# A change to a kernel

A Trainium2 kernel in Tile. Each change is traced through the code before it is run; then its result is given, and at the end why.

## The inputs

From the reference program:

~~~python
kernel_name = 'mk_adj_ffn_d2_adj_256_08e486'
~~~

The reference program's inputs, by name, type and shape:

~~~text
x: float32 [4096, 256]
adj: int32 [4096, 4096]
L0_gnn_W: float32 [4, 256, 64]
L0_gnn_a1: float32 [4, 64]
L0_gnn_a2: float32 [4, 64]
L0_ffn_ln_w: float32 [256]
L0_ffn_ln_b: float32 [256]
L0_ffn_W: float32 [256, 256]
L0_ffn_b: float32 [256]
L1_gnn_t: float32 []
L1_gnn_W1: float32 [4, 256, 64]
L1_gnn_a1: float32 [4, 128]
L1_gnn_W2: float32 [4, 256, 64]
L1_gnn_a2: float32 [4, 128]
L1_ffn_router_w1: float32 [256, 128]
L1_ffn_router_b1: float32 [128]
L1_ffn_router_w2: float32 [128, 6]
L1_ffn_router_b2: float32 [6]
L1_ffn_expert_w1: float32 [6, 256, 256]
L1_ffn_expert_b1: float32 [6, 256]
L1_ffn_expert_w2: float32 [6, 256, 256]
L1_ffn_expert_b2: float32 [6, 256]
L1_ffn_expert_w3: float32 [6, 256, 256]
L1_ffn_expert_b3: float32 [6, 256]
~~~

## The kernel

This version passes the check below. Parts that the changes do not touch are left out, as marked.

~~~python
import functools
import math
from contextlib import ExitStack
import concourse.bass as bass
import concourse.tile as tile
from concourse import mybir
from concourse.masks import make_identity
from concourse._compat import with_exitstack
F32 = mybir.dt.float32
BF16 = mybir.dt.bfloat16
F16 = mybir.dt.float16
I32 = mybir.dt.int32
AF = mybir.ActivationFunctionType
OP = mybir.AluOpType
AX = mybir.AxisListType
PSUM = bass.MemoryType.PSUM
DRAM = bass.MemoryType.DRAM
P = 128
C = 256
KC = C // P
H = 4
D = C // H
E = 6
G = 4
EPS = 1e-5
LEAK = 0.2
FFN_STEPS = 30
DV = D + 1
BIG = 2.0**60
SCALE = 2.0**-4
LOW = 2.0**11
TINY = 1e-30
def bcast_rows(ap, n=P):
    return bass.AP(tensor=ap.tensor, offset=ap.offset, ap=[[0, n]] + [list(x) for x in ap.ap])
@with_exitstack
def gnn_ffn_kernel(ctx: ExitStack, tc: tile.TileContext, a: dict, out: bass.AP):
    nc = tc.nc
    x, adj = a["x"], a["adj"]
    N = x.shape[0]
    NT = N // P
    NG = NT // G
    GR = G * P
    NJ = NT // 2
    const = ctx.enter_context(tc.tile_pool(name="const", bufs=1))
    keep = ctx.enter_context(tc.tile_pool(name="keep", bufs=1))
    stream = ctx.enter_context(tc.tile_pool(name="stream", bufs=4))
    dram = ctx.enter_context(tc.tile_pool(name="dram", bufs=1, space=DRAM))
    ident = const.tile([P, P], F32, name="ident")
    make_identity(nc, ident)
    ident16 = const.tile([P, P], BF16, name="ident16")
    nc.gpsimd.tensor_copy(ident16, ident)
    mone = const.tile([P, 1], F32, name="mone")
    nc.gpsimd.memset(mone, -1.0)
    ones = const.tile([2 * H, P], F32, name="ones")
    nc.gpsimd.memset(ones, 1.0)
    lnscale = const.tile([P, 1], F32, name="lnscale")
    nc.gpsimd.memset(lnscale, math.log(SCALE * LOW))
    mhalf = const.tile([P, G], F32, name="mhalf")
    nc.gpsimd.memset(mhalf, -0.5)
    edges = dram.tile([NT, P, N], BF16, name="edges")
    fd = dram.tile([2 * H, N], F32, name="fd")
    x1d = dram.tile([N, C], F32, name="x1d")
    x2d = dram.tile([N, C], F32, name="x2d")
    h1d = dram.tile([N, C], F32, name="h1d")
    x3d = dram.tile([N, C], F32, name="x3d")
    def rows_of(t, g):
        return t[g * GR : (g + 1) * GR, :].rearrange("(r p) c -> p r c", p=P)
    ahead = {}
    def rows_in():
        return stream.tile([P, G * C], F32, name="rows")
    def load_ahead(src, g, view=rows_of):
        t = rows_in().rearrange("p (r c) -> p r c", c=C)
        nc.sync.dma_start(t, view(src, g))
        ahead[g] = t
    def over_std(pool, src):
        st = pool.tile([P, G, 6], F32, name="ln_st")
        mv = pool.tile([P, G, 2], F32, name="ln_mv")
        for r in range(G):
            nc.vector.bn_stats(st[:, r, :], src[:, r, :])
        for r in range(G):
            nc.vector.bn_aggr(mv[:, r, :], st[:, r, :])
        rstd = pool.tile([P, G], F32, name="ln_rstd")
        nc.vector.tensor_scalar(rstd, mv[:, :, 1], EPS, None, op0=OP.add)
        nc.gpsimd.tensor_tensor(rstd, rstd, mhalf, OP.pow)
        return rstd, mv
    def transposed(psum, src, name="tp"):
        ps = psum.tile([P, KC, GR], F32, name=name)
        for k in range(KC):
            for r in range(G):
                nc.tensor.transpose(ps[:, k, r * P : (r + 1) * P], src[:, r, k * P : (k + 1) * P], ident)
        return ps
    def turned(q):
        return q % 8 in (1, 4, 6)
    sign = const.tile([P, NT], F32, name="sign")
    nc.gpsimd.memset(sign, 1.0)
    for q in range(NJ):
        if turned(q):
            nc.gpsimd.memset(sign[:, 2 * q : 2 * q + 2], -1.0)
    mean = const.tile([P, P], F32, name="mean")
    nc.gpsimd.memset(mean, 1.0 / C)
    def weights(tag, W, a_src, a_dst, norm):
        w = keep.tile([P, KC, C + 2 * H], F32, name=f"{tag}_w")
        def load(pool):
            for k in range(KC):
                nc.scalar.dma_start(
                    w[:, k, :C].rearrange("p (h o) -> p h o", h=H),
                    W[:, k * P : (k + 1) * P, :].rearrange("h p o -> p h o"),
                )
            ab = pool.tile([P, 2, H, D], F32, name=f"{tag}_ab")
            nc.scalar.dma_start(ab[:, 0], bcast_rows(a_src))
            nc.scalar.dma_start(ab[:, 1], bcast_rows(a_dst))
            return ab
        def make(pool, small_ps, ab):
            prod = pool.tile([P, 2, H, D], F32, name="prod")
            for k in range(KC):
                wk = w[:, k, :C].rearrange("p (h o) -> p h o", h=H)
                for s in range(2):
                    nc.vector.tensor_tensor(prod[:, s], wk, ab[:, s], OP.mult)
                nc.vector.tensor_reduce(
                    w[:, k, C:].rearrange("p (s h) -> p s h", s=2), prod, axis=AX.X, op=OP.add
                )
            if norm:
                pt = small_ps()[:, : C + 2 * H]
                for k in range(KC):
                    nc.tensor.matmul(pt, mean, w[:, k, :], start=(k == 0), stop=(k == KC - 1))
                for k in range(KC):
                    nc.vector.tensor_tensor(w[:, k, :], w[:, k, :], pt, OP.subtract)
        return w, (load, make)
    def attention(tag, src, norm, w, others, chunks, first, finish, following):
        starts = [sum(chunks[:c]) for c in range(len(chunks))]
        CM = max(chunks)
        with ExitStack() as scope:
            lay = scope.enter_context(tc.tile_pool(name=f"{tag}_lay", bufs=1))
            vals = lay.tile([P, NT, H, 2, 2, DV], F16, name="vals")
            r = lay.tile([P, NT, H], F32, name="r")
            f2b = lay.tile([P, NT, H], F32, name="f2b")
            hs = lay.tile([P, 1, H, DV], F32, name="hs")
            mask = scope.enter_context(tc.tile_pool(name=f"{tag}_mask", bufs=4))
            fpool = scope.enter_context(tc.tile_pool(name=f"{tag}_f", bufs=2))
            end = None if first else scope.enter_context(tc.tile_pool(name=f"{tag}_end", bufs=1))
            masks, arow, f1b = {}, {}, {}
            def load_f1(c, h):
                n0, w = starts[c] * P, chunks[c] * P
                f1b[c, h] = fpool.tile([P, CM * P], F32, name="f1b")
                nc.sync.dma_start(f1b[c, h][:, :w], bcast_rows(fd[h, n0 : n0 + w]))
            def load_mask(c, g):
                n0, w = starts[c] * P, chunks[c] * P
                m = masks[c, g] = mask.tile([P, 8, CM * P], BF16, name="m")
                nc.sync.dma_start(
                    m[:, :, :w], edges[g * 8 : (g + 1) * 8, :, n0 : n0 + w].rearrange("j p n -> p j n")
                )
            def load_rows(c, j):
                nt = chunks[c]
                arow[c, j] = rows_in().bitcast(BF16).rearrange("p (t n) -> p t n", n=2 * P)
                nc.gpsimd.dma_start(
                    arow[c, j][:, :nt, :],
                    adj[starts[c] * P : (starts[c] + nt) * P, j * P : (j + 2) * P].rearrange("(t p) n -> p t n", p=P),
                )
            def turn(pool, c, j):
                nt = chunks[c]
                tp = pool.tile([P, 8 * P], BF16, name="tp_m")
                for t in range(nt):
                    nc.tensor.transpose(
                        tp[:, t * P : (t + 1) * P], arow[c, j - j % 2][:, t, (j % 2) * P : (j % 2 + 1) * P], ident16
                    )
                return tp
            def to_mask(dst, tp, c, j):
                w = chunks[c] * P
                if turned(j // 2):
                    nc.vector.tensor_scalar(dst[:, :w], tp[:, :w], 0.0, -1.0, op0=OP.is_le, op1=OP.add)
                else:
                    nc.vector.tensor_scalar(dst[:, :w], tp[:, :w], 0.0, None, op0=OP.is_gt)
            def first_masks(pool, j):
                g = j // 8
                if j % 8 == 0:
                    masks[0, g] = mask.tile([P, 8, CM * P], BF16, name="m")
                for jj in (j, j + 1):
                    to_mask(masks[0, g][:, jj % 8, :], turn(pool, 0, jj), 0, jj)
                if j % 8 == 6:
                    w = chunks[0] * P
                    nc.sync.dma_start(
                        edges[g * 8 : (g + 1) * 8, :, :w].rearrange("j p n -> p j n"), masks[0, g][:, :, :w]
                    )
            with ExitStack() as ps:
                prep = ps.enter_context(tc.tile_pool(name=f"{tag}_prep", bufs=1))
                work = ps.enter_context(tc.tile_pool(name=f"{tag}_pw", bufs=2))
                ps_t = ps.enter_context(tc.tile_pool(name=f"{tag}_ppt", bufs=1, space=PSUM))
                ps_s = ps.enter_context(tc.tile_pool(name=f"{tag}_pps", bufs=1, space=PSUM))
                ps_h = ps.enter_context(tc.tile_pool(name=f"{tag}_pph", bufs=1, space=PSUM))
                ps_m = ps.enter_context(tc.tile_pool(name=f"{tag}_ppm", bufs=1, space=PSUM))
                xs = prep.tile([P, KC, NG], F32, name="xs")
                fs = prep.tile([P, NT, 2 * H], F32, name="fs")
                mb = prep.tile([P, 1, H], F32, name="mb")
                rows, xTs, halves, stds = {}, {}, {}, {}
                def small_ps():
                    return ps_s.tile([P, 512], F32, name="sp")
                def load(g):
                    if g in ahead:
                        rows[g] = ahead.pop(g)
                    elif first:
                        rows[g] = work.tile([P, G, C], F32, name="t", bufs=3)
                        nc.sync.dma_start(rows[g], rows_of(src, g))
                    else:
                        load_ahead(src, g)
                        rows[g] = ahead.pop(g)
                def columns(g):
                    n = rows[g]
                    if norm:
                        stds[g] = over_std(work, n)[0]
                    pt = transposed(ps_t, n)
                    xT = xTs[g] = work.tile([P, KC, GR], F32, name="xT")
                    if norm:
                        nc.scalar.copy(xT, pt)
                    else:
                        for k in range(KC):
                            nc.scalar.activation(
                                xT[:, k, :], pt[:, k, :], AF.Identity, accum_out=xs[:, k, g : g + 1]
                            )
                def greatest():
                    fm = prep.tile([P, 2 * H], F32, name="fm")
                    nc.vector.tensor_reduce(fm, fs[:, :G, :].rearrange("p t s -> p s t"), axis=AX.X, op=OP.max)
                    pt = small_ps()
                    nc.tensor.transpose(pt[: 2 * H, :P], fm, ident)
                    fx = prep.tile([2 * H, 1], F32, name="fx")
                    nc.vector.tensor_reduce(fx, pt[: 2 * H, :P], axis=AX.X, op=OP.max)
                    dm = prep.tile([2 * H, 2 * H], F32, name="dm")
                    nc.vector.tensor_scalar(dm, ident[: 2 * H, : 2 * H], fx, None, op0=OP.mult)
                    pt = small_ps()
                    nc.tensor.matmul(pt[:, : 2 * H], ones, dm, start=True, stop=True)
                    nc.vector.tensor_copy(mb[:, 0, :], pt[:, H : 2 * H])
                def products(g):
                    xT = xTs.pop(g)
                    phs = []
                    for i in range(G):
                        if i % 2 == 0:
                            phs.append(ps_h.tile([P, 2, 512], F32, name=f"ph{i // 2}"))
                        for k in range(KC):
                            nc.tensor.matmul(
                                phs[-1][:, i % 2, : C + 2 * H],
                                xT[:, k, i * P : (i + 1) * P],
# ... lines 241 to 245 left out
                    for i, ph in enumerate(phs):
                        t = g * G + 2 * i
                        f = ph[:, :, C : C + 2 * H]
                        if norm:
# ... lines 250 to 252 left out
                            )
                        else:
                            nc.vector.tensor_copy(fs[:, t : t + 2, :], f)
                    if g == 0:
                        greatest()
                    gm = work.tile([P, G, H], F32, name="gm")
                    nc.vector.tensor_tensor(gm, fs[:, at, H:], mb.to_broadcast([P, G, H]), OP.subtract)
                    bd = work.tile([P, 2, G, H], F32, name="bd")
# ... lines 261 to 265 left out
                    nc.tensor.transpose(
                        pt[: G * 2 * H, :P], fs[:, at, :].rearrange("p t s -> p (t s)"), ident
                    )
                    n = rows.pop(g)
                    if norm:
                        for k in range(KC):
                            for i in range(G):
                                nc.tensor.matmul(
                                    pt[:, P + k : P + k + 1],
                                    n[:, i, k * P : (k + 1) * P],
# ... lines 276 to 280 left out
                    rt = work.tile([G * 2 * H, P], F32, name="rt")
                    nc.scalar.copy(rt, pt[: G * 2 * H, :P])
                    nc.sync.dma_start(
                        fd[:, g * GR : (g + 1) * GR].rearrange("s (t p) -> t s p", p=P), rt
                    )
                    if (g + 1) * G == -(-chunks[0] // G) * G:
                        load_f1(0, 0)
                    b = bd
                    if norm:
                        b = work.tile([P, 2, G, H], F32, name="b")
                        nc.gpsimd.tensor_tensor(
                            b, bd, stds.pop(g)[:, None, :, None].to_broadcast([P, 2, G, H]), OP.mult
                        )
                    return phs, bd, b
                def upper(g, phs, bd, b):
                    at = slice(g * G, (g + 1) * G)
                    vs = []
                    for part in range(2):
                        v = halves[g, part] = work.tile([P, G, H, DV], F32, name="v", bufs=4)
                        nc.gpsimd.tensor_copy(v[:, :, :, D : D + 1], bd[:, part, :, :, None])
                        vs.append(v)
                    for i, ph in enumerate(phs):
                        for part in range(2):
                            nc.vector.tensor_tensor(
                                vs[part][:, 2 * i : 2 * i + 2, :, :D],
                                ph[:, :, :C].rearrange("p i (h o) -> p i h o", h=H),
                                b[:, part, 2 * i : 2 * i + 2, :, None].to_broadcast([P, 2, H, D]),
                                OP.mult,
                            )
                    for part in range(2):
                        nc.scalar.activation(vals[:, at, :, part, 0, :], vs[part], AF.Copy, scale=1.0 / LOW)
                def lower(g):
                    at = slice(g * G, (g + 1) * G)
                    for part in range(2):
                        nc.vector.scalar_tensor_tensor(
                            vals[:, at, :, part, 1, :].rearrange("p t h c -> p (t h) c"),
                            vals[:, at, :, part, 0, :].rearrange("p t h c -> p (t h) c"),
                            -LOW,
                            halves.pop((g, part)).rearrange("p t h c -> p (t h) c"),
                            op0=OP.mult,
                            op1=OP.add,
                        )
                if first:
                    for j in range(0, 6, 2):
                        load_rows(0, j)
                load(0)
                load(1)
                if not first:
                    load_mask(0, 0)
                made_masks = 0
                late = [functools.partial(make, prep, small_ps, get(prep)) for get, make in others]
                if late:
                    late.pop(0)()
                for g in range(NG + 2):
                    if g + 2 < NG:
# ... lines 336 to 346 left out
                    if first:
                        for _ in range(2 if g in (1, 2, 3, 4, 5, 6) else 1):
                            if made_masks < NT:
                                first_masks(ps_m, made_masks)
                                if made_masks + 6 < NT:
                                    load_rows(0, made_masks + 6)
                                made_masks += 2
                    elif g in (2, 4, 6):
                        load_mask(0, g // 2)
                    if g in (3, 5) and late:
                        late.pop(0)()
                if first:
                    assert made_masks == NT
                nc.vector.tensor_tensor(r, fs[:, :, :H], mb.to_broadcast([P, NT, H]), OP.add)
                nc.scalar.activation(r, r, AF.Exp, scale=1.0 - LEAK)
                xt = prep.tile([P, KC], F32, name="xt")
                nc.vector.tensor_reduce(xt, xs, axis=AX.X, op=OP.add)
                xsb = prep.tile([P, KC, P], F32, name="xsb")
                nc.gpsimd.tensor_copy(xsb, xt[:, :, None].to_broadcast([P, KC, P]))
                pt = small_ps()
                for k in range(KC):
                    nc.tensor.matmul(pt[:, :C], xsb[:, k, :], w[:, k, :C], start=(k == 0), stop=(k == KC - 1))
                nc.scalar.activation(
                    hs[:, 0, :, :D], pt[:, :C].rearrange("p (h o) -> p h o", h=H), AF.Copy, scale=TINY
                )
                nc.gpsimd.memset(hs[:, 0, :, D : D + 1], TINY * N)
            if first:
                end = scope.enter_context(tc.tile_pool(name=f"{tag}_end", bufs=1))
                made = scope.enter_context(tc.tile_pool(name=f"{tag}_made", bufs=2))
            work = scope.enter_context(tc.tile_pool(name=f"{tag}_work", bufs=2))
            ps_o = scope.enter_context(tc.tile_pool(name=f"{tag}_pso", bufs=1, space=PSUM))
            ps_m = scope.enter_context(tc.tile_pool(name=f"{tag}_psm", bufs=1, space=PSUM)) if first else None
            units = [(c, h, q) for c in range(len(chunks)) for h in range(H) for q in range(NJ)]
            steps, accs = {}, {}
            def step_of(c, h, q):
                w = chunks[c] * P
                st = steps[c, h, q] = work.tile([P, 2, CM * P], BF16, name="st", bufs=3)
                for s in range(2):
                    nc.scalar.activation(
                        st[:, s, :w], f1b[c, h][:, :w], AF.Relu, bias=f2b[:, 2 * q + s, h : h + 1], scale=BIG
                    )
            def sums(c, h):
                u = end.tile([P, CM, 2, DV], F32, name="u")
                for i0, n, acc in accs.pop((c, h)):
                    both = acc[:, :n, : 4 * DV].rearrange("p i (b s c) -> p i b s c", b=2, s=2)
                    lo = end.tile([P, 4, 2, DV], F32, name="lo", bufs=2)
                    nc.scalar.activation(lo[:, :n], both[:, :, :, 1, :], AF.Copy, scale=1.0 / LOW)
                    nc.vector.tensor_tensor(u[:, i0 : i0 + n], both[:, :, :, 0, :], lo[:, :n], OP.add)
                return u
            def close(c, h, u):
                nt, t0 = chunks[c], starts[c]
                v = u[:, :, 0, :]
                nc.vector.tensor_tensor(
                    v[:, :nt], v[:, :nt], r[:, t0 : t0 + nt, h : h + 1].to_broadcast([P, nt, DV]), OP.mult
                )
                nc.vector.tensor_tensor(v[:, :nt], v[:, :nt], u[:, :nt, 1, :], OP.add)
                yield
                nc.vector.tensor_tensor(v[:, :nt], v[:, :nt], hs[:, :, h, :].to_broadcast([P, nt, DV]), OP.add)
                z = end.tile([P, CM, 1], F32, name="z", bufs=2)
                nc.vector.reciprocal(z[:, :nt], v[:, :nt, D : D + 1])
                o = v[:, :, :D]
                nc.vector.tensor_tensor(o[:, :nt], v[:, :nt, :D], z[:, :nt].to_broadcast([P, nt, D]), OP.mult)
                e = end.tile([P, CM, D], F32, name="e")
                nc.scalar.activation(e[:, :nt], o[:, :nt], AF.Exp)
                yield
                finish(t0, nt, h, o[:, :nt], e[:, :nt], end)
            todo = []
            def make(c):
                n0, w = starts[c] * P, chunks[c] * P
                load_rows(c, 0)
                load_rows(c, 2)
                for j in range(NT):
                    if j % 2 == 0:
                        st = made.tile([P, 2, CM * P], BF16, name="ms")
                        if j + 4 < NT:
                            load_rows(c, j + 4)
                    tp = turn(ps_m, c, j)
                    yield
                    to_mask(st[:, j % 2, :], tp, c, j)
                    if j % 2 == 1:
                        nc.sync.dma_start(
                            edges[j - 1 : j + 1, :, n0 : n0 + w].rearrange("j p n -> p j n"), st[:, :, :w]
                        )
                    if j < NT - 4:
                        yield
            step_of(*units[0])
            closing, making = None, None
            for at, (c, h, q) in enumerate(units):
                nt, w = chunks[c], chunks[c] * P
                if q == 0 and h == 0 and first and c + 1 < len(chunks):
                    making = make(c + 1)
                if q == 4 and at + NJ < len(units):
                    load_f1(*units[at + NJ - 4][:2])
                if at + 1 < len(units):
                    step_of(*units[at + 1])
                m = masks[c, q // 4][:, 2 * (q % 4) : 2 * (q % 4) + 2, :w]
                st = steps.pop((c, h, q))
                m1 = work.tile([P, 2, CM * P], BF16, name="m1", bufs=3)
                nc.vector.tensor_tensor(
                    m1[:, :, :w], st[:, :, :w], m, OP.logical_and if turned(q) else OP.min
                )
                if not turned(q):
                    m2 = work.tile([P, 2, CM * P], BF16, name="m2")
                    nc.vector.tensor_tensor(m2[:, :, :w], m, m1[:, :, :w], OP.subtract)
                if making is not None:
                    next(making, None)
                if q == 0:
                    if at:
                        pc, ph_ = units[at - 1][:2]
                        closing = close(pc, ph_, sums(pc, ph_))
                    half = [4, nt - 4] if nt > 6 else [nt // 2, nt - nt // 2]
                    accs[c, h] = [
                        (0, half[0], ps_o.tile([P, 4, 512], F32, name="acc0")),
                        (half[0], half[1], ps_o.tile([P, CM - 4, 512], F32, name="acc1")),
                    ]
                elif q in (2, 4, 6) and closing is not None:
                    next(closing, None)
                for k in range(2):
                    for s in range(2):
# ... lines 466 to 468 left out
                        for i in range(n):
                            rows = slice((i0 + i) * P, (i0 + i + 1) * P)
                            if turned(q):
                                ops = [(m1, slice(0, 4 * DV)), (m, slice(2 * DV, 4 * DV))]
                            else:
                                ops = [(m1, slice(0, 2 * DV)), (m2, slice(2 * DV, 4 * DV))]
                            for n_, (lhs, cols) in enumerate(ops):
                                nc.tensor.matmul(
                                    acc[:, i, cols],
                                    lhs[:, s, rows],
                                    v[:, cols],
                                    start=(j == 0 and n_ == 0),
                                    stop=(j == NT - 1 and n_ == 1),
                                    skip_group_check=True,
                                )
                if h == H - 1 and q % 4 == 3 and c + 1 < len(chunks):
                    load_mask(c + 1, q // 4)
                if at == len(units) - 8:
                    for g in range(3):
                        load_ahead(*following[:1], g, *following[1:])
# ... lines 489 to 491 left out
    def to_rows(dst, src=None):
        def finish(t, n, h, u, e, work):
            def block(x):
                return x[t * P : (t + n) * P, h * D : (h + 1) * D].rearrange("(r p) d -> p r d", p=P)
            if src is None:
                nc.vector.tensor_scalar(u, u, 0.0, -1.0, op0=OP.max, op1=OP.add)
            else:
                old = work.tile([P, 8, D], F32, name="old")
                nc.sync.dma_start(old[:, :n], block(src))
                nc.vector.scalar_tensor_tensor(u, u, 0.0, old[:, :n], op0=OP.max, op1=OP.add)
            nc.vector.scalar_tensor_tensor(e, e, 1.0, u, op0=OP.min, op1=OP.add)
            nc.sync.dma_start(block(dst), e)
        return finish
    w0, make = weights("g0", a["L0_gnn_W"], a["L0_gnn_a1"], a["L0_gnn_a2"], True)
    gw, makers = [], []
    for n in range(2):
        av = a[f"L1_gnn_a{n + 1}"]
        for got, to in zip(weights(f"g{n + 1}", a[f"L1_gnn_W{n + 1}"], av[:, :D], av[:, D:], not n), (gw, makers)):
            to.append(got)
    attention("g0", x, True, w0, [make, *makers], [4, 7, 7, 7, 7], True, to_rows(x1d, x), [x1d])
    with ExitStack() as scope:
        one = scope.enter_context(tc.tile_pool(name="f_one", bufs=1))
        wT = one.tile([P, KC, C], F32, name="wT")
        bias = one.tile([P, C], F32, name="bias")
        last = one.tile([P, C], F32, name="last")
        y = one.tile([P, NT, C], F32, name="y")
        work = scope.enter_context(tc.tile_pool(name="f_work", bufs=3))
        small = scope.enter_context(tc.tile_pool(name="f_small", bufs=6))
        x1 = {}
        def load(g):
            if g not in ahead:
                load_ahead(x1d, g)
            x1[g] = ahead.pop(g)
        def init(g):
            t = x1.pop(g)
            rstd, mv = over_std(small, t)
            rs = small.tile([P, G], F32, name="rs")
            nc.vector.tensor_scalar(rs, rstd, 100.0, None, op0=OP.mult)
            nm = small.tile([P, G], F32, name="nm")
            nc.vector.scalar_tensor_tensor(nm, mv[:, :, 0], -1.0, rs, op0=OP.mult, op1=OP.mult)
            for r in range(G):
                nc.scalar.activation(
                    y[:, g * G + r, :], t[:, r, :], AF.Identity, scale=rs[:, r : r + 1], bias=nm[:, r : r + 1]
                )
        load(0)
        load(1)
        with tc.tile_pool(name="f_prep", bufs=1) as prep, tc.tile_pool(name="f_pps", bufs=1, space=PSUM) as pps:
            ln = prep.tile([2 * KC, P], F32, name="ln")
            nc.scalar.dma_start(ln[:KC], a["L0_ffn_ln_w"].rearrange("(k p) -> k p", p=P))
            nc.scalar.dma_start(ln[KC:], a["L0_ffn_ln_b"].rearrange("(k p) -> k p", p=P))
            wr = prep.tile([P, KC, C], F32, name="wr")
# ... lines 543 to 545 left out
            ps = pps.tile([P, 2 * KC], F32, name="ps_ln")
            nc.tensor.transpose(ps, ln, ident[: 2 * KC, : 2 * KC])
            lnT = prep.tile([P, 2 * KC], F32, name="lnT")
            nc.vector.tensor_scalar(lnT, ps, 100.0, None, op0=OP.mult)
            lbb = prep.tile([P, KC, P], F32, name="lbb")
            nc.vector.tensor_copy(lbb, lnT[:, KC:, None].to_broadcast([P, KC, P]))
            ps = pps.tile([P, KC, C], F32, name="ps_w")
            for k in range(KC):
                for o in range(KC):
                    nc.tensor.transpose(ps[:, k, o * P : (o + 1) * P], wr[:, o, k * P : (k + 1) * P], ident)
            raw = prep.tile([P, KC, C], F32, name="raw")
            nc.vector.tensor_copy(raw, ps)
            ps = pps.tile([P, C], F32, name="ps_b")
            for k in range(KC):
                nc.tensor.matmul(ps, lbb[:, k, :], raw[:, k, :], start=(k == 0), stop=(k == KC - 1))
            nc.vector.scalar_tensor_tensor(bias, bias, 100.0, ps, op0=OP.mult, op1=OP.add)
            nc.vector.tensor_scalar(last, bias, -100.0, None, op0=OP.add)
            for k in range(KC):
                nc.vector.tensor_scalar(raw[:, k, :], raw[:, k, :], lnT[:, k : k + 1], None, op0=OP.mult)
            ps = pps.tile([P, C], F32, name="ps_m")
            for k in range(KC):
                nc.tensor.matmul(ps, mean, raw[:, k, :], start=(k == 0), stop=(k == KC - 1))
            for k in range(KC):
                nc.vector.tensor_tensor(wT[:, k, :], raw[:, k, :], ps, OP.subtract)
        ps_t = scope.enter_context(tc.tile_pool(name="f_pst", bufs=2, space=PSUM))
        ps_o = scope.enter_context(tc.tile_pool(name="f_pso", bufs=2, space=PSUM))
        th, zs, rs, zT = {}, {}, {}, {}
        units = FFN_STEPS * NG
        for at in range(units + 4):
# ... lines 575 to 581 left out
            if at < units:
                g = at % NG
                th[at] = work.tile([P, G, C], F32, name="th")
# ... lines 585 to 588 left out
            if 0 <= at - 1 < units:
                z = zs[at - 1] = work.tile([P, G, C], F32, name="z", bufs=4)
                nc.scalar.activation(z, th.pop(at - 1), AF.Silu, scale=0.01)
                rs[at - 1] = over_std(small, z)[0]
            if 0 <= at - 3 < units:
# ... lines 594 to 596 left out
                po = ps_o.tile([P, G, C], F32, name="po")
# ... lines 598 to 623 left out
            if 0 <= at - 2 < units:
                zT[at - 2] = work.tile([P, KC, GR], F32, name="zT")
                nc.scalar.copy(zT[at - 2], pt)
    RH = a["L1_ffn_router_w1"].shape[1]
# ... lines 628 to 633 left out
    NB = 1 + 2 * KC * E
# ... lines 635 to 642 left out
    def runs_of(t, g):
        return t[g * GR : (g + 1) * GR, :].rearrange("(p r) c -> p r c", r=G)
# ... lines 645 to 656 left out
    with ExitStack() as scope:
        TR = 2 * P
        T = 2 * N // TR + E - 1
        T2 = 2 * T
        one = scope.enter_context(tc.tile_pool(name="m_one", bufs=1))
        bT = one.tile([P, NB], F32, name="bT")
        acc = one.tile([P, NT, C], F32, name="acc")
        ws = one.tile([P, 2, NT], F32, name="ws")
        bsel = one.tile([P, T, 2 * KC], F32, name="bsel")
        expert = one.tile([P, T], I32, name="expert")
        dest = one.tile([P, T2], I32, name="dest")
        source = one.tile([P, T2], I32, name="source")
        ew = [one.tile([P, E, KC, C], F32, name=f"ew{i}") for i in range(3)]
        b3 = one.tile([P, E, C], F32, name="b3")
        nd = dram.tile([N, C], F32, name="nd")
        yd = dram.tile([2 * N + T * TR, C], F32, name="yd")
        with ExitStack() as rs:
            work = rs.enter_context(tc.tile_pool(name="r_work", bufs=2))
            rone = rs.enter_context(tc.tile_pool(name="r_one", bufs=1))
            psum = rs.enter_context(tc.tile_pool(name="r_ps", bufs=1, space=PSUM))
            ps_t = rs.enter_context(tc.tile_pool(name="r_pst", bufs=2, space=PSUM))
            def bank(name):
                return psum.tile([P, 512], F32, name=name)
# ... lines 680 to 682 left out
            lg = rone.tile([P, NT, E], F32, name="lg")
            rows, stds, fTs, rhs = {}, {}, {}, {}
            for g in range(NG + 2):
# ... lines 686 to 690 left out
                if 2 <= g:
# ... lines 692 to 695 left out
                    rh = rhs[g - 2] = work.tile([RH, GR], F32, name="rh")
                    nc.scalar.activation(rh, ps[:RH], AF.Relu, bias=bT[:RH, 0:1])
                if 1 <= g <= NG:
# ... lines 699 to 701 left out
                    nmr = work.tile([P, G], F32, name="nmr")
                    nc.vector.scalar_tensor_tensor(nmr, mv[:, :, 0], -1.0, rstd, op0=OP.mult, op1=OP.mult)
                    n = work.tile([P, G, C], F32, name="n")
# ... lines 705 to 709 left out
                    fT = fTs[u] = work.tile([P, KC, GR], F32, name="fT")
# ... lines 711 to 731 left out
            def numbers(name, pattern, base, step, dtype=F32):
                shape = [P] + [n for _, n in pattern]
                ti = rone.tile(shape, I32, name=f"{name}_i")
                nc.gpsimd.iota(ti, pattern=[list(x) for x in pattern], base=base, channel_multiplier=step)
                tf = rone.tile(shape, dtype, name=name)
                nc.gpsimd.tensor_copy(tf, ti)
                return tf
            HB = NT // 2
# ... lines 740 to 742 left out
            code = rone.tile([P, 2, NT, 2], F16, name="code")
# ... lines 744 to 748 left out
            before = rone.tile([P, P], F32, name="before")
# ... lines 750 to 753 left out
            before16 = rone.tile([P, P], BF16, name="before16")
            nc.gpsimd.tensor_copy(before16, before)
            all16 = rone.tile([P, P], BF16, name="all16")
            nc.gpsimd.memset(all16, 1.0)
            def over(t, n=NT, m=E):
                return t[:, :, None].to_broadcast([P, n, m])
            def best(src, name):
                t = rone.tile([P, NT], F32, name=name)
                nc.vector.tensor_reduce(t, src, axis=AX.X, op=OP.max)
                return t
            nc.vector.tensor_tensor(lg, lg, over(best(lg, "lmax")), OP.subtract)
            nc.scalar.activation(lg, lg, AF.Exp)
            tot = rone.tile([P, NT], F32, name="tot")
# ... lines 767 to 769 left out
            order = rone.tile([P, NT, E], F32, name="order")
            for e in range(E):
                nc.gpsimd.memset(order[:, :, e : e + 1], float(E - e))
            hot = rone.tile([P, 2, NT, E], F32, name="hot")
# ... lines 774 to 782 left out
            any_ = rone.tile([P, E, NT], BF16, name="any")
            nc.vector.tensor_tensor(any_.rearrange("p e t -> p t e"), hot[:, 0], hot[:, 1], OP.add)
            upto = rone.tile([P, E, NT], BF16, name="upto")
            below = rone.tile([P, E, NT], BF16, name="below")
# ... lines 787 to 794 left out
            ends = rone.tile([P, 2, E], F32, name="ends")
            nc.vector.tensor_copy(ends, psb[:, : 2 * E].rearrange("p (s e) -> p s e", s=2))
            count = rone.tile([P, E], F32, name="count")
            nc.vector.tensor_tensor(count, ends[:, 1], ends[:, 0], OP.subtract)
            many = rone.tile([P, E, N // TR], F32, name="many")
# ... lines 800 to 807 left out
            tiles = rone.tile([P, E], F32, name="tiles")
            nc.vector.tensor_reduce(tiles, many, axis=AX.X, op=OP.add)
            first = rone.tile([P, E], F32, name="first")
            nc.vector.tensor_tensor_scan(first, tiles, tiles, 0.0, OP.add, OP.max)
            nc.vector.tensor_tensor(first, first, tiles, OP.subtract)
            shift = rone.tile([P, E], F32, name="shift")
            nc.vector.scalar_tensor_tensor(shift, first, float(TR), ends[:, 0], op0=OP.mult, op1=OP.subtract)
            at_ = rone.tile([P, E, NT], F32, name="at_")
# ... lines 816 to 818 left out
            mine = rone.tile([P, 2, NT, E], F32, name="mine")
            for i in range(2):
                nc.vector.tensor_tensor(mine[:, i], hot[:, i], at_.rearrange("p e t -> p t e"), OP.mult)
            pos = rone.tile([P, 2, NT], F32, name="pos")
            nc.vector.tensor_reduce(pos, mine, axis=AX.X, op=OP.add)
            posi = rone.tile([P, 2, NT], I32, name="posi")
            nc.vector.tensor_copy(posi, pos)
            nc.vector.tensor_scalar(posi, posi, 7, None, op0=OP.arith_shift_right)
            hi = rone.tile([P, 2, NT], F16, name="hi")
            nc.vector.tensor_copy(hi, posi)
            lo = rone.tile([P, 2, NT], F16, name="lo")
            nc.vector.scalar_tensor_tensor(lo, hi, -float(P), pos, op0=OP.mult, op1=OP.add)
            psi = bank("ps_r")
            for b in range(2 * NT // HB):
                i, t0 = b // 2, b % 2 * HB
                here = slice(t0, t0 + HB)
                ohl = work.tile([P, P, HB], F16, name="ohl")
# ... lines 836 to 838 left out
                ohh = work.tile([P, T2, HB], F32, name="ohh")
# ... lines 840 to 852 left out
            lst = rone.tile([P, T2, 2], F32, name="lst")
            nc.vector.tensor_copy(lst, psi[:, : 2 * T2].rearrange("p (n w) -> p n w", w=2))
            none = rone.tile([P, T2], F32, name="none")
            nc.vector.scalar_tensor_tensor(none, lst[:, :, 1], 0.0, place, op0=OP.is_equal, op1=OP.mult)
            df = rone.tile([P, T2], F32, name="df")
            nc.vector.scalar_tensor_tensor(df, lst[:, :, 1], float(GR), lst[:, :, 0], op0=OP.mult, op1=OP.add)
            nc.vector.scalar_tensor_tensor(df, df, -float(GR), none, op0=OP.add, op1=OP.add)
            sf = rone.tile([P, T2], F32, name="sf")
# ... lines 861 to 864 left out
            seen = rone.tile([P, T, E - 1], F32, name="seen")
# ... lines 866 to 871 left out
            ex = rone.tile([P, T], F32, name="ex")
            nc.vector.tensor_reduce(ex, seen, axis=AX.X, op=OP.add)
            nc.vector.tensor_copy(expert, ex)
            ohe = rone.tile([P, T, E], F32, name="ohe")
# ... lines 876 to 878 left out
            sel = rone.tile([P, T, 2 * KC, E], F32, name="sel")
# ... lines 880 to 892 left out
        work = scope.enter_context(tc.tile_pool(name="m_work", bufs=3))
        ps_t = scope.enter_context(tc.tile_pool(name="m_pst", bufs=2, space=PSUM))
        ps_h = scope.enter_context(tc.tile_pool(name="m_psh", bufs=2, space=PSUM))
        ps_o = scope.enter_context(tc.tile_pool(name="m_pso", bufs=2, space=PSUM))
        rows, xT, hT, which, held = {}, {}, {}, {}, {}
        scatters = []
        def gather(i):
            rows[i] = work.tile([P, 2, C], F32, name="gx", bufs=4)
            for r in range(2):
                nc.gpsimd.indirect_dma_start(
                    out=rows[i][:, r, :],
                    out_offset=None,
                    in_=nd[:, :],
                    in_offset=bass.IndirectOffsetOnAxis(ap=source[:, 2 * i + r : 2 * i + r + 1], axis=0),
                )
        def turn(i):
            src = rows.pop(i)
            pt = ps_t.tile([P, KC, TR], F32, name="pt")
            for k in range(KC):
                for r in range(2):
                    nc.tensor.transpose(pt[:, k, r * P : (r + 1) * P], src[:, r, k * P : (k + 1) * P], ident)
            xT[i] = work.tile([P, KC, TR], F32, name="xT")
            nc.vector.tensor_copy(xT[i], pt)
        def fetch(i):
            which[i] = nc.values_load(
                expert[0:1, i : i + 1],
                engines=[mybir.EngineType.PE, mybir.EngineType.DVE, mybir.EngineType.Activation],
                min_val=0,
                max_val=E - 1,
                skip_runtime_bounds_check_because="a count of E - 1 comparisons",
            )
            held[i] = []
            for layer, copy in enumerate((nc.vector.tensor_copy, nc.scalar.copy)):
                held[i].append(work.tile([P, KC, C], F32, name=f"w{layer}"))
                copy(held[i][layer], ew[layer][:, bass.DynSlice(which[i], 1)].rearrange("p o k c -> p (o k) c"))
        def hidden(i, layer, src):
            ph = ps_h.tile([P, KC, TR], F32, name=f"ph{layer}")
# ... lines 930 to 939 left out
            hT[i] = work.tile([P, KC, TR], F32, name=f"h{layer}")
# ... lines 941 to 946 left out
        def result(i):
            src = hT.pop(i)
            po = ps_o.tile([P, 2, C], F32, name="po")
# ... lines 950 to 959 left out
            y = work.tile([P, 2, C], F32, name="ye")
# ... lines 961 to 994 left out
        def back(g, i):
            y = work.tile([P, G, C], F32, name="y", bufs=8)
            nc.sync.dma_start(y, runs_of(yd, i * NG + g))
            return y
# ... lines 999 to 1010 left out
_INS = [
# ... lines 1012 to 1017 left out
def kernel(**inputs):
# ... lines 1019 to 1023 left out
    for name in _INS:
        v = _np.ascontiguousarray(inputs[name])
        arrays[f"in_{name}_dram"] = v
        args[name] = nc.dram_tensor(
            f"in_{name}_dram", v.shape, mybir.dt.from_np(v.dtype), kind="ExternalInput"
        ).ap()
    out = nc.dram_tensor("out_0_dram", arrays["in_x_dram"].shape, F32, kind="ExternalOutput").ap()
# ... lines 1031 to 1035 left out
~~~

## The check

Each version is built for the chip and then run in the instruction-level simulator with its race detector on. The run must end, and the outputs must be finite and agree with the reference within bounds. A version can fail by a data race, a semaphore race, a deadlock, NaN or inf, wrong values, a read of memory that it has not written, or a refusal by the build. The simulator fills memory that was never written with NaN and refuses most reads of bytes that still belong to an earlier tile. Tile gives a tile its slot at its first write; tiles of one tag take their slots in the order in which the code first writes them, while other ready work may be reordered; a deadlock over slots is found when the kernel is built.

## Change 1, to the kernel above

~~~diff
--- before.py
+++ after.py
@@ -47,8 +47,6 @@
     dram = ctx.enter_context(tc.tile_pool(name="dram", bufs=1, space=DRAM))
     ident = const.tile([P, P], F32, name="ident")
     make_identity(nc, ident)
-    ident16 = const.tile([P, P], BF16, name="ident16")
-    nc.gpsimd.tensor_copy(ident16, ident)
     mone = const.tile([P, 1], F32, name="mone")
     nc.gpsimd.memset(mone, -1.0)
     ones = const.tile([2 * H, P], F32, name="ones")
@@ -57,7 +55,7 @@
     nc.gpsimd.memset(lnscale, math.log(SCALE * LOW))
     mhalf = const.tile([P, G], F32, name="mhalf")
     nc.gpsimd.memset(mhalf, -0.5)
-    edges = dram.tile([NT, P, N], BF16, name="edges")
+    edges = dram.tile([N, N], BF16, name="edges")
     fd = dram.tile([2 * H, N], F32, name="fd")
     x1d = dram.tile([N, C], F32, name="x1d")
     x2d = dram.tile([N, C], F32, name="x2d")
@@ -90,7 +88,7 @@
                 nc.tensor.transpose(ps[:, k, r * P : (r + 1) * P], src[:, r, k * P : (k + 1) * P], ident)
         return ps
     def turned(q):
-        return q % 8 in (1, 4, 6)
+        return q % 3 == 0
     sign = const.tile([P, NT], F32, name="sign")
     nc.gpsimd.memset(sign, 1.0)
     for q in range(NJ):
@@ -138,7 +136,7 @@
             mask = scope.enter_context(tc.tile_pool(name=f"{tag}_mask", bufs=4))
             fpool = scope.enter_context(tc.tile_pool(name=f"{tag}_f", bufs=2))
             end = None if first else scope.enter_context(tc.tile_pool(name=f"{tag}_end", bufs=1))
-            masks, arow, f1b = {}, {}, {}
+            masks, f1b = {}, {}
             def load_f1(c, h):
                 n0, w = starts[c] * P, chunks[c] * P
                 f1b[c, h] = fpool.tile([P, CM * P], F32, name="f1b")
@@ -146,48 +144,31 @@
             def load_mask(c, g):
                 n0, w = starts[c] * P, chunks[c] * P
                 m = masks[c, g] = mask.tile([P, 8, CM * P], BF16, name="m")
+                nc.sync.dma_start_transpose(m[:, :, :w], edges[n0 : n0 + w, g * 8 * P : (g + 1) * 8 * P])
+            def load_edges(dst, t, q):
+                nq = dst.shape[1]
+                nc.gpsimd.dma_start(
+                    dst, adj[t * P : (t + 1) * P, q * 2 * P : (q + nq) * 2 * P].rearrange("p (q n) -> p q n", n=2 * P)
+                )
+            def to_masks(rows, t, q):
+                nq = rows.shape[1]
+                a = -q % 3
+                b = a + (nq - a) // 3 * 3
+                plain = [rows[:, a:b].rearrange("p (i r) n -> p i r n", r=3)[:, :, 1:]]
+                plain += [x for x in (rows[:, :a], rows[:, b + 1 :]) if x.shape[1]]
+                for x in plain:
+                    nc.vector.tensor_scalar(x, x, 0.0, None, op0=OP.is_gt)
+                x = rows[:, a::3]
+                nc.vector.tensor_scalar(x, x, 0.0, -1.0, op0=OP.is_le, op1=OP.add)
                 nc.sync.dma_start(
-                    m[:, :, :w], edges[g * 8 : (g + 1) * 8, :, n0 : n0 + w].rearrange("j p n -> p j n")
-                )
-            def load_rows(c, j):
-                nt = chunks[c]
-                arow[c, j] = rows_in().bitcast(BF16).rearrange("p (t n) -> p t n", n=2 * P)
-                nc.gpsimd.dma_start(
-                    arow[c, j][:, :nt, :],
-                    adj[starts[c] * P : (starts[c] + nt) * P, j * P : (j + 2) * P].rearrange("(t p) n -> p t n", p=P),
-                )
-            def turn(pool, c, j):
-                nt = chunks[c]
-                tp = pool.tile([P, 8 * P], BF16, name="tp_m")
-                for t in range(nt):
-                    nc.tensor.transpose(
-                        tp[:, t * P : (t + 1) * P], arow[c, j - j % 2][:, t, (j % 2) * P : (j % 2 + 1) * P], ident16
-                    )
-                return tp
-            def to_mask(dst, tp, c, j):
-                w = chunks[c] * P
-                if turned(j // 2):
-                    nc.vector.tensor_scalar(dst[:, :w], tp[:, :w], 0.0, -1.0, op0=OP.is_le, op1=OP.add)
-                else:
-                    nc.vector.tensor_scalar(dst[:, :w], tp[:, :w], 0.0, None, op0=OP.is_gt)
-            def first_masks(pool, j):
-                g = j // 8
-                if j % 8 == 0:
-                    masks[0, g] = mask.tile([P, 8, CM * P], BF16, name="m")
-                for jj in (j, j + 1):
-                    to_mask(masks[0, g][:, jj % 8, :], turn(pool, 0, jj), 0, jj)
-                if j % 8 == 6:
-                    w = chunks[0] * P
-                    nc.sync.dma_start(
-                        edges[g * 8 : (g + 1) * 8, :, :w].rearrange("j p n -> p j n"), masks[0, g][:, :, :w]
-                    )
+                    edges[t * P : (t + 1) * P, q * 2 * P : (q + nq) * 2 * P].rearrange("p (q n) -> p q n", n=2 * P), rows
+                )
             with ExitStack() as ps:
                 prep = ps.enter_context(tc.tile_pool(name=f"{tag}_prep", bufs=1))
                 work = ps.enter_context(tc.tile_pool(name=f"{tag}_pw", bufs=2))
                 ps_t = ps.enter_context(tc.tile_pool(name=f"{tag}_ppt", bufs=1, space=PSUM))
                 ps_s = ps.enter_context(tc.tile_pool(name=f"{tag}_pps", bufs=1, space=PSUM))
                 ps_h = ps.enter_context(tc.tile_pool(name=f"{tag}_pph", bufs=1, space=PSUM))
-                ps_m = ps.enter_context(tc.tile_pool(name=f"{tag}_ppm", bufs=1, space=PSUM))
                 xs = prep.tile([P, KC, NG], F32, name="xs")
                 fs = prep.tile([P, NT, 2 * H], F32, name="fs")
                 mb = prep.tile([P, 1, H], F32, name="mb")
@@ -197,9 +178,6 @@
                 def load(g):
                     if g in ahead:
                         rows[g] = ahead.pop(g)
-                    elif first:
-                        rows[g] = work.tile([P, G, C], F32, name="t", bufs=3)
-                        nc.sync.dma_start(rows[g], rows_of(src, g))
                     else:
                         load_ahead(src, g)
                         rows[g] = ahead.pop(g)
@@ -320,14 +298,18 @@
                             op0=OP.mult,
                             op1=OP.add,
                         )
-                if first:
-                    for j in range(0, 6, 2):
-                        load_rows(0, j)
                 load(0)
                 load(1)
-                if not first:
+                if first:
+                    staged = []
+                    for t in range(chunks[0]):
+                        if t % 2 == 0:
+                            m = mask.tile([P, 8, CM * P], BF16, name="m")
+                            m = m.rearrange("p j n -> p (j n)")[:, : 2 * N].rearrange("p (t n) -> p t n", t=2)
+                        staged.append(m[:, t % 2].rearrange("p (q n) -> p q n", n=2 * P))
+                        load_edges(staged[t], t, 0)
+                else:
                     load_mask(0, 0)
-                made_masks = 0
                 late = [functools.partial(make, prep, small_ps, get(prep)) for get, make in others]
                 if late:
                     late.pop(0)()
@@ -345,18 +327,15 @@
                     if 1 <= g <= NG:
                         upper(g - 1, *now)
                     if first:
-                        for _ in range(2 if g in (1, 2, 3, 4, 5, 6) else 1):
-                            if made_masks < NT:
-                                first_masks(ps_m, made_masks)
-                                if made_masks + 6 < NT:
-                                    load_rows(0, made_masks + 6)
-                                made_masks += 2
+                        if 2 <= g < 2 + chunks[0]:
+                            to_masks(staged[g - 2], g - 2, 0)
+                        if g == 2 + chunks[0]:
+                            for i in range(4):
+                                load_mask(0, i)
                     elif g in (2, 4, 6):
                         load_mask(0, g // 2)
                     if g in (3, 5) and late:
                         late.pop(0)()
-                if first:
-                    assert made_masks == NT
                 nc.vector.tensor_tensor(r, fs[:, :, :H], mb.to_broadcast([P, NT, H]), OP.add)
                 nc.scalar.activation(r, r, AF.Exp, scale=1.0 - LEAK)
                 xt = prep.tile([P, KC], F32, name="xt")
@@ -372,10 +351,8 @@
                 nc.gpsimd.memset(hs[:, 0, :, D : D + 1], TINY * N)
             if first:
                 end = scope.enter_context(tc.tile_pool(name=f"{tag}_end", bufs=1))
-                made = scope.enter_context(tc.tile_pool(name=f"{tag}_made", bufs=2))
             work = scope.enter_context(tc.tile_pool(name=f"{tag}_work", bufs=2))
             ps_o = scope.enter_context(tc.tile_pool(name=f"{tag}_pso", bufs=1, space=PSUM))
-            ps_m = scope.enter_context(tc.tile_pool(name=f"{tag}_psm", bufs=1, space=PSUM)) if first else None
             units = [(c, h, q) for c in range(len(chunks)) for h in range(H) for q in range(NJ)]
             steps, accs = {}, {}
             def step_of(c, h, q):
@@ -412,23 +389,17 @@
                 finish(t0, nt, h, o[:, :nt], e[:, :nt], end)
             todo = []
             def make(c):
-                n0, w = starts[c] * P, chunks[c] * P
-                load_rows(c, 0)
-                load_rows(c, 2)
-                for j in range(NT):
-                    if j % 2 == 0:
-                        st = made.tile([P, 2, CM * P], BF16, name="ms")
-                        if j + 4 < NT:
-                            load_rows(c, j + 4)
-                    tp = turn(ps_m, c, j)
-                    yield
-                    to_mask(st[:, j % 2, :], tp, c, j)
-                    if j % 2 == 1:
-                        nc.sync.dma_start(
-                            edges[j - 1 : j + 1, :, n0 : n0 + w].rearrange("j p n -> p j n"), st[:, :, :w]
-                        )
-                    if j < NT - 4:
-                        yield
+                halves = [(starts[c] + t, q) for t in range(chunks[c]) for q in (0, NJ // 2)]
+                got = {}
+                for i in range(-2, len(halves)):
+                    if i + 2 < len(halves):
+                        t = rows_in().bitcast(BF16).rearrange("p (q n) -> p q n", n=2 * P)
+                        got[i + 2] = t
+                        load_edges(t, *halves[i + 2])
+                    if i >= 0:
+                        for _ in range(4):
+                            yield
+                        to_masks(got.pop(i), *halves[i])
             step_of(*units[0])
             closing, making = None, None
             for at, (c, h, q) in enumerate(units):
@@ -508,7 +479,7 @@
         av = a[f"L1_gnn_a{n + 1}"]
         for got, to in zip(weights(f"g{n + 1}", a[f"L1_gnn_W{n + 1}"], av[:, :D], av[:, D:], not n), (gw, makers)):
             to.append(got)
-    attention("g0", x, True, w0, [make, *makers], [4, 7, 7, 7, 7], True, to_rows(x1d, x), [x1d])
+    attention("g0", x, True, w0, [make, *makers], [4, 4, 8, 8, 8], True, to_rows(x1d, x), [x1d])
     with ExitStack() as scope:
         one = scope.enter_context(tc.tile_pool(name="f_one", bufs=1))
         wT = one.tile([P, KC, C], F32, name="wT")
~~~

### Trace

1. Hunks in order.
   - `ident16` goes, along with its gpsimd copy.
   - `edges` changes from `[NT, P, N]` to `[N, N]` in DRAM, so rows are now destination nodes.
   - `turned(q)` becomes `q % 3 == 0`, which also feeds `sign`.
   - `load_mask` becomes one `dma_start_transpose` from `edges`. `load_rows`, `turn`, `to_mask` and `first_masks` give way to `load_edges` and `to_masks`.
   - The `_ppm` PSUM pool goes. The prep tag `t` goes, so `load` always uses the stream tag `rows`.
   - Chunk 0 is staged in tiles of tag `m`. `to_masks` runs at g = 2..5 and `load_mask(0, 0..3)` at g = 6.
   - Pools `made` and `_psm` go.
   - `make(c)` becomes a generator over half rows with four yields each.
   - Chunks change from `[4, 7, 7, 7, 7]` to `[4, 4, 8, 8, 8]`.

2. Sizes. The old chunks sum to 32 and the new ones also sum to 32, so NT = 32, N = 4096, NJ = 16, NG = 8. CM goes from 7 to 8.

3. PSUM. In prep, `tp` takes 2 banks, `sp` 1, and `ph0` and `ph1` 2 each: 7 banks. In the main phase `acc0` takes 4 and `acc1` takes `CM - 4` = 4: 8 of 8 banks. `_psm` is gone, so this fits. For nt = 8, `half` is [4, 4]; for nt = 4 it is [2, 2].

4. Is there SBUF room in the first attention's main phase? Bytes per partition, from printed tiles:
   - const about 1760, three weights 6336, stream 16384
   - lay 66560 + 512 + 512 + 1056 = 68640
   - mask 4 × 16384 = 65536, `f1b` 8192
   - work 12288 + 12288 + 8192 = 32768
   - end 4160 + 4160 + 64 + 2048 + 2048 = 12480

   The total is 212096. The Trainium skill's SBUF page gives about 208 KiB usable. It fits by about 700 bytes, with hidden persistent tiles as a small risk. In prep the change is +8192 (mask) + 1024 (`f1b`) − 12288 (`t`) − 256, a reduction.

5. `turned` at q = 0. The first matmul for j = 0 now writes columns 0..4·DV with `start`. The second adds `m` onto 2·DV..4·DV without `start`, and those bits were set by the first. Accumulation is therefore right. The mask value −1 and `logical_and` go with turned pairs; `sign` is set from the same function over tiles 2q and 2q+1. Where `sign` is consumed is in left-out lines. No mismatch appears in the printed ones.

6. Does `to_masks` cover each pair once?
   - q = 0, nq = 16: a = 0, b = 15. Plain takes offsets 1, 2 of five triples. Turned takes 0, 3, ..., 15.
   - q = 0, nq = 8: a = 0, b = 6. Plain takes 1, 2, 4, 5 and then 7. Turned takes 0, 3, 6.
   - q = 8, nq = 8: a = 1, b = 7. Plain takes 2, 3, 5, 6 and 0. Turned takes 1, 4, 7, which are q = 9, 12, 15.

   Every pair is converted once, in place. Empty slices are filtered by `if x.shape[1]`; whether forming one is accepted cannot be read here. `load_edges` casts on gpsimd, where the DMA page of the Trainium skill puts casting.

7. Chunk 0. A mask tile holds 8 × 1024 = 8192 elements = 2N, so two rows of tiles fit and four rows take two slots. `to_masks(staged[g - 2], g - 2, 0)` covers t = 0..3 at g = 2..5. At g = 6 the four `load_mask` calls read `edges[0:512, ...]`, all written by then. The first two use the free slots. The last two need the staged slots, whose last accessors are the stores issued earlier. There is no cycle.

8. The transpose reads 2-byte data from DRAM with row counts 512 or 1024, multiples of 16, into SBUF, issued from `nc.sync` only. That keeps one transposing stream. Column `jj*128 + p` lands at `m[p, jj, n]`, the old layout.

9. When does `make(c + 1)` finish, given that `load_mask` now needs all rows of the chunk? Formerly `load_mask(c, 0)` needed only j = 0..7, written early. Now it reads `edges[n0 : n0 + w, 0:1024]`, which needs the q = 0 half of every tile in the chunk.
   The generator is advanced once per unit by `next(making, None)`. A chunk has H × NJ = 64 units. `making = make(c + 1)` is set in unit 0, before that unit's advance.

10. Generator by hand. The first advance loads halves 0, 1, 2 and stops at the first yield of i = 0. Advances 2, 3, 4 consume the other yields. Advance 5 runs `to_masks(got.pop(0), ...)`. So half i is stored at advance 4(i + 1) + 1.
    - Chunk 1 (4 tiles, 8 halves): the last half, i = 7, is at advance 33.
    - Chunk 2 (8 tiles, 16 halves): i = 11 is at advance 49, i = 12 at 53, i = 14 at 61, i = 15 at 65.

11. The load point is `if h == H - 1 and q % 4 == 3`. Its first hit is h = 3, q = 3, unit 51, after 52 advances. For chunk 1 everything is stored by advance 33, so it closes. For chunk 2, prepared during c = 1, halves 12..15 are not yet stored: tiles t = 6, 7 of the chunk, rows 1792..2047 counted from starts[2] = 8 as 1024 + 768. `load_mask(2, 0)` takes columns 0:1024 of all 1024 rows, so 256 of its rows have no earlier writer.

12. Could a later or earlier write supply them? `edges` rows 1792..2047 are written only by `to_masks` for those tiles. Chunk 0 wrote rows 0..511 and chunk 1 rows 512..1023. Tile takes dependencies from trace order, so the later stores are ordered behind this read rather than before it. This holds on any schedule.
    Half 15 is worse. It needs advance 65, but unit 0 of c = 2 replaces `making` with `make(3)` before its advance, so it is never stored. `load_mask(2, 2)` at unit 59 and `load_mask(2, 3)` at unit 63 read it anyway. The same happens for chunk 3. For chunk 4 the old generator survives into c = 4 and stores half 15 there, after the loads.

13. Could left-out lines advance `making` again? The gap inside the matmul loop sits between `for s in range(2):` and `for i in range(n):`, where it binds `j`, `v` and the acc loop. The other follows the last printed line of the unit body. The diff changes neither. Nothing printed gives a second advance.

14. Stream slots. At most three `got` tiles are live in four buffers, and an abandoned tile's only accessor is its load. There is no deadlock.

15. Weighing. Space and the transposing DMA's output form are small risks at build. The certain fault is `load_mask(2, 0)` reading DRAM rows of `edges` before any store to them, on every schedule. Such bytes are NaN in the simulator, so the alternative label is NaN downstream through `m`, `m1` and the matmuls. The read of unwritten memory comes first. The forecast is a failure by a read of never-written memory.

Verdict before the run: it reads memory that it has not written, or goes out of bounds (chance of passing: 4 in 100).

### Result

The version produced NaN or inf.

~~~text
NonfiniteError: edges_79 has 262144 nan elements, 25%
~~~

## Trying a fix

Steps 10 to 12 found this fault: `load_mask(2, 0)` reads a 1024 by 1024 block of `edges` before halves 12 and 14 are stored. Their 256 rows by 1024 columns are the message's 262144 elements, 25%. The generator's four yields per half need shortening.

~~~diff
--- before.py
+++ after.py
@@ -398,5 +398,5 @@
                         load_edges(t, *halves[i + 2])
                     if i >= 0:
-                        for _ in range(4):
+                        for _ in range(3):
                             yield
                         to_masks(got.pop(i), *halves[i])
~~~

Half i is now stored at advance 3(i + 1) + 1, so half 15 comes at advance 49, before the first `load_mask` after advance 52 and before `making` is replaced. Chunk 1 ends at advance 25. At most three staged tiles still share four slots, and no space is added. The remaining risk is a wrong value from the transposed layout or the new `turned` pattern, whose left-out users cannot be read; passing is likely. Chance of passing: 80 in 100.

The patched version passed the check.

The pass confirms that three yields per half cure the fault: every store of a chunk is now traced before the loads that read it, with no extra order. The patched version was not run on a chip. It gives up the wider spacing between a half's load and its conversion; the rest of the change stays. The forecast's doubts about the transposed layout and `turned` did not come true under this check.

## Why change 1 failed

Tile takes dependencies from trace order: a store must be traced before the load for Tile to order it ahead of that load.

Before the change, a `load_mask` needed only its own eight column tiles j. The old generator stored j = 7 at advance 16 and the last pair at advance 61, ahead of the load of the last group after advance 64.

A chip (not run) would be harmed too: the load would take stale DRAM bytes as mask values.

The trace in hindsight. The forecast named the right fault under the wrong label: the verdict and step 15 expected a read of unwritten memory, and the run reported NaN. Steps 10 to 12 decided the fault.

Step 15 is false where it places the NaN "downstream through `m`, `m1` and the matmuls": the message names `edges_79`, the source of the load itself.

The patched version's pass settles, for build and simulator, the doubts about space (step 4), the use of `sign` (step 5), the empty slices (step 6) and the transposing DMA (step 8). Step 13 rested on left-out lines; the exact match of the message with the counted advances supports it.

To carry over. When a producer generator is stepped once per loop unit and a change alters what a consumer load needs or when the stores come, count for each load the advance of the last store that it needs, in the largest chunk too, and compare it with the advances made before that load and before the generator is replaced.
